# A change to a kernel

A Trainium2 kernel in Tile for eight cores. Each change is traced through the code before it is run; then its result is given, and at the end why.

## The inputs

From the reference program:

~~~python
kernel_name = 'mk_decoder_postln_d1_seqx_r8_2f1f39'
~~~

The reference program's inputs, by name, type and shape, before any split over the cores:

~~~text
x: bfloat16 [16, 64, 512]
ctx_4096: bfloat16 [16, 64, 512]
L0_attn_w_gate: bfloat16 [1376, 512]
L0_attn_w_up: bfloat16 [1376, 512]
L0_attn_w_down: bfloat16 [512, 1376]
L0_xattn_Wq: bfloat16 [512, 512]
L0_xattn_bq: bfloat16 [512]
L0_xattn_Wk: bfloat16 [512, 512]
L0_xattn_bk: bfloat16 [512]
L0_xattn_Wv: bfloat16 [512, 512]
L0_xattn_bv: bfloat16 [512]
L0_xattn_interference: bfloat16 [16, 4, 4]
L0_xattn_amp: bfloat16 [1]
L0_xattn_Wo: bfloat16 [512, 512]
L0_xattn_bo: bfloat16 [512]
L0_ffn_W_base: bfloat16 [512, 512]
L0_ffn_b_base: bfloat16 [512]
L0_ffn_W_router: bfloat16 [8, 512]
L0_ffn_lora_A: bfloat16 [8, 16, 512]
L0_ffn_lora_B: bfloat16 [8, 512, 16]
~~~

## The kernel

This version passes the check below. Lines that stand in the diff are not repeated here, as marked.

~~~python
from concourse import mybir
Alu = mybir.AluOpType
Act = mybir.ActivationFunctionType
AX = mybir.AxisListType
bf = mybir.dt.bfloat16
f16 = mybir.dt.float16
f32 = mybir.dt.float32
u16 = mybir.dt.uint16
CORES = ("core_a", "core_b", "hbm")
I = 1376
# ... lines 11 to 359 stand in the diff
~~~

## The check

Each version is built for the chip and then run in the instruction-level simulator with its race detector on. The run must end, and the outputs must be finite and agree with the reference within bounds. A version can fail by a data race, a semaphore race, a deadlock, NaN or inf, wrong values, a read of memory that it has not written, or a refusal by the build. The simulator fills memory that was never written with NaN and refuses most reads of bytes that still belong to an earlier tile. Tile gives a tile its slot at its first write; tiles of one tag take their slots in the order in which the code first writes them, while other ready work may be reordered; a deadlock over slots is found when the kernel is built.

## Change 1, to the kernel above

~~~diff
--- before.py
+++ after.py
@@ -11,349 +11,407 @@
 IP = 1408
 KEEP = 688
 EPS = 1e-5
-BIG = 1e30
 def input_shard_spec():
     return {"x": (CORES, None, None), "ctx_4096": (CORES, None, None)}
 def kernel(tc, ins, outs):
     nc = tc.nc
+    with (
+        tc.sbuf_pool(name="sb", bufs=1) as sb,
+        tc.psum_pool(name="ps", bufs=1) as ps,
+        tc.manual_schedule(),
+    ):
+        body(tc, nc, ins, outs, sb, ps)
+def body(tc, nc, ins, outs, sb, ps):
     x = ins["x"].rearrange("b s h -> (b s) h")
     ctx = ins["ctx_4096"].rearrange("b s h -> (b s) h")
     wg, wu, wd = ins["L0_attn_w_gate"], ins["L0_attn_w_up"], ins["L0_attn_w_down"]
     out = outs[0].rearrange("b s h -> (b s) h")
-    with (
-        tc.sbuf_pool(name="sb", bufs=1) as sb,
-        tc.psum_pool(name="ps", bufs=1) as ps,
-    ):
-        def mm_tile(name):
-            return ps.tile([128, 512], f32, name=name, tag="mm", bufs=3)
-        def sc_tile(name):
-            return ps.tile([128, 512], f32, name=name, tag="sc", bufs=3)
-        def tp_tile(name):
-            return ps.tile([128, 1024], bf, name=name, tag="tp", bufs=2)
-        xT = sb.tile([128, 4, 128], bf, name="xT")
-        nc.sync.dma_start(out=xT[:], in_=x, transpose=True)
-        blocks = ((0, 512), (512, 1024), (1024, I))
-        wgT = [sb.tile([128, 4, b - a], bf, name=f"wgT{i}") for i, (a, b) in enumerate(blocks)]
-        wuT = [sb.tile([128, 4, b - a], bf, name=f"wuT{i}") for i, (a, b) in enumerate(blocks)]
-        for i, (a, b) in enumerate(blocks):
-            nc.sync.dma_start(out=wgT[i][:], in_=wg[a:b, :], transpose=True)
-        inter = sb.tile([64, 4], bf, name="inter")
-        nc.scalar.dma_start(out=inter[:], in_=ins["L0_xattn_interference"].rearrange("h i j -> (h i) j"))
-        amp = sb.tile([1, 1], bf, name="amp")
-        nc.scalar.dma_start(out=amp[:], in_=ins["L0_xattn_amp"][:].unsqueeze(0))
-        b12 = sb.tile([12, 128], bf, name="b12")
-        for i, n in enumerate(("q", "k", "v")):
-            nc.scalar.dma_start(out=b12[4 * i:4 * i + 4, :], in_=ins[f"L0_xattn_b{n}"].rearrange("(c p) -> c p", p=128))
-        bo = sb.tile([1, 512], bf, name="bo")
-        nc.scalar.dma_start(out=bo[:], in_=ins["L0_xattn_bo"][:].unsqueeze(0))
-        bb = sb.tile([1, 512], bf, name="bb")
-        nc.scalar.dma_start(out=bb[:], in_=ins["L0_ffn_b_base"][:].unsqueeze(0))
-        wr = sb.tile([8, 512], bf, name="wr")
-        nc.scalar.dma_start(out=wr[:], in_=ins["L0_ffn_W_router"][:, :])
-        ctxT = sb.tile([128, 4, 128], bf, name="ctxT")
-        nc.sync.dma_start(out=ctxT[:], in_=ctx, transpose=True)
-        wn = {}
-        for n in "kvq":
-            wn[n] = sb.tile([128, 4, 512], bf, name=f"w{n}")
-        def load_nat(n):
-            nc.sync.dma_start(out=wn[n][:], in_=ins[f"L0_xattn_W{n}"].rearrange("(c p) i -> p c i", p=128))
-        load_nat("k")
-        for i, (a, b) in enumerate(blocks):
-            nc.sync.dma_start(out=wuT[i][:], in_=wu[a:b, :], transpose=True)
-        wdT = sb.tile([128, 11, 512], bf, name="wdT")
-        nc.sync.dma_start(out=wdT[:, 0:10, :], in_=wd[:, 0:1280], transpose=True)
-        nc.sync.dma_start(out=wdT[:, 10, :], in_=wd[:, I - 128:I], transpose=True)
-        load_nat("v")
-        load_nat("q")
-        woT = sb.tile([128, 4, 512], bf, name="woT")
-        nc.sync.dma_start(out=woT[:], in_=ins["L0_xattn_Wo"][:, :], transpose=True)
-        aT = sb.tile([128, 4, 128], bf, name="aT")
-        nc.sync.dma_start(out=aT[:], in_=ins["L0_ffn_lora_A"].rearrange("e r d -> (e r) d"), transpose=True)
-        lb = sb.tile([128, 4, 8, 16], bf, name="lb")
+    def mm_tile(name):
+        return ps.tile([128, 512], f32, name=name, tag="mm", bufs=2)
+    def sc_tile(name):
+        return ps.tile([128, 512], f32, name=name, tag="sc", bufs=4)
+    def tp_tile(name):
+        return ps.tile([128, 1024], bf, name=name, tag="tp", bufs=2)
+    V, S, P, T = nc.vector, nc.scalar, nc.gpsimd, nc.tensor
+    def t_load(name, src, shape):
+        t = sb.tile(shape, bf, name=name)
+        nc.sync.dma_start(out=t[:], in_=src, transpose=True)
+        return t
+    xT = t_load("xT", x, [128, 4, 128])
+    blocks = ((0, 512), (512, 1024), (1024, I))
+    wgT = [t_load(f"wgT{i}", wg[a:b, :], [128, 4, b - a]) for i, (a, b) in enumerate(blocks)]
+    bias = sb.tile([128, 5, 512], bf, name="bias")
+    V.memset(bias[:], 0.0)
+    scr = sb.tile([128, 8], f32, name="scr")
+    V.memset(scr[:], 0.0)
+    S.activation(scr[:, 0:1], scr[:, 1:2], Act.Silu)
+    inter = sb.tile([64, 4], bf, name="inter")
+    S.dma_start(out=inter[:], in_=ins["L0_xattn_interference"].rearrange("h i j -> (h i) j"))
+    inter16 = sb.tile([16, 16], bf, name="inter16")
+    S.dma_start(out=inter16[:], in_=ins["L0_xattn_interference"].rearrange("h i j -> h (i j)"))
+    amp = sb.tile([1, 1], bf, name="amp")
+    S.dma_start(out=amp[:], in_=ins["L0_xattn_amp"][:].unsqueeze(0))
+    for i, n in enumerate(("L0_xattn_bq", "L0_xattn_bk", "L0_xattn_bv", "L0_xattn_bo", "L0_ffn_b_base")):
+        S.dma_start(out=bias[0:1, i, :], in_=ins[n][:].unsqueeze(0))
+    wr = sb.tile([8, 512], bf, name="wr")
+    S.dma_start(out=wr[:], in_=ins["L0_ffn_W_router"][:, :])
+    wuT = [t_load(f"wuT{i}", wu[a:b, :], [128, 4, b - a]) for i, (a, b) in enumerate(blocks)]
+    wdT = sb.tile([128, 11, 512], bf, name="wdT")
+    nc.sync.dma_start(out=wdT[:, 0:10, :], in_=wd[:, 0:1280], transpose=True)
+    nc.sync.dma_start(out=wdT[:, 10, :], in_=wd[:, I - 128:I], transpose=True)
+    ctxT = t_load("ctxT", ctx, [128, 4, 128])
+    wkT = t_load("wkT", ins["L0_xattn_Wk"][:, :], [128, 4, 512])
+    wqT = t_load("wqT", ins["L0_xattn_Wq"][:, :], [128, 4, 512])
+    wvT = t_load("wvT", ins["L0_xattn_Wv"][:, :], [128, 4, 512])
+    woT = t_load("woT", ins["L0_xattn_Wo"][:, :], [128, 4, 512])
+    aT = t_load("aT", ins["L0_ffn_lora_A"].rearrange("e r d -> (e r) d"), [128, 4, 128])
+    lb = sb.tile([128, 4, 8, 16], bf, name="lb")
+    for c in range(4):
+        nc.sync.dma_start(out=lb[:, c], in_=ins["L0_ffn_lora_B"][:, 128 * c:128 * (c + 1), :].rearrange("e p r -> p e r"))
+    wbT = t_load("wbT", ins["L0_ffn_W_base"][:, :], [128, 4, 512])
+    ones = sb.tile([128, 128], bf, name="ones")
+    V.memset(ones[:], 1.0)
+    warm = mm_tile("warm")
+    for i in range(10):
+        T.matmul(warm[:, 0:128], ones[:], ones[:], start=True, stop=True)
+    def keep_warm(n, width=128):
+        for _ in range(n):
+            T.matmul(warm[:, 0:width], ones[:], ones[:, 0:width], start=True, stop=True)
+    ident = sb.tile([128, 128], bf, name="ident")
+    P.memset(ident[:], 0.0)
+    P.affine_select(ident[:], ident[:], pattern=[[-1, 128]], compare_op=Alu.not_equal, fill=1.0, base=0, channel_multiplier=1)
+    sel = sb.tile([64, 512], bf, name="sel")
+    P.memset(sel[:], 0.0)
+    P.affine_select(
+        sel[:].rearrange("p (c d i) -> p c d i", c=16, d=8), sel[:].rearrange("p (c d i) -> p c d i", c=16, d=8),
+        pattern=[[-4, 16], [0, 8], [-1, 4]], compare_op=Alu.not_equal, fill=1.0, base=0, channel_multiplier=1)
+    selh = sb.tile([16, 512], bf, name="selh")
+    P.memset(selh[:], 0.0)
+    P.affine_select(
+        selh[:].rearrange("p (c d) -> p c d", c=16), selh[:].rearrange("p (c d) -> p c d", c=16),
+        pattern=[[-1, 16], [0, 32]], compare_op=Alu.not_equal, fill=1.0, base=0, channel_multiplier=1)
+    mhalf = sb.tile([128, 1], f32, name="mhalf")
+    P.memset(mhalf[:], -0.5)
+    eye4 = sb.tile([128, 4, 4], f32, name="eye4")
+    P.memset(eye4[:], 0.0)
+    for j in range(4):
+        P.memset(eye4[:, j, j:j + 1], 1.0)
+    gains = sb.tile([128, 4], f32, name="gains")
+    for i, gain in enumerate((1.0, 0.75, 0.55, 0.4)):
+        P.memset(gains[:, i:i + 1], gain / 590.0)
+    mask4 = sb.tile([128, 4], f32, name="mask4")
+    V.tensor_reduce(mask4[:], ident[:].rearrange("p (g j) -> p j g", j=4), axis=AX.X, op=Alu.add)
+    bdm = sb.tile([128, 32], f32, name="bdm")
+    V.tensor_reduce(bdm[:], ident[:].rearrange("p (g j) -> p g j", j=4), axis=AX.X, op=Alu.add)
+    bdmx = sb.tile([128, 32, 4], bf, name="bdmx")
+    V.tensor_copy(bdmx[:], bdm[:].unsqueeze(2).to_broadcast([128, 32, 4]))
+    apr = sc_tile("apr")
+    for c in range(4):
+        T.matmul(apr[:, 4 * c:4 * c + 4], sel[:, 128 * c:128 * (c + 1)], inter[:], start=True, stop=True)
+    for c in range(4):
+        T.matmul(apr[:, 32 + 16 * c:48 + 16 * c], selh[:, 128 * c:128 * (c + 1)], inter16[:], start=True, stop=True)
+    T.matmul(apr[:, 16:17], ones[0:1, :], amp[:], start=True, stop=True)
+    asb = sb.tile([128, 1], f32, name="asb")
+    V.tensor_scalar(asb[:], apr[:, 16:17], 0.1, None, op0=Alu.mult)
+    rv = sb.tile([128, 4, 4], f32, name="rv")
+    V.scalar_tensor_tensor(rv[:], apr[:, 0:16].rearrange("p (c m) -> p c m", c=4), asb[:],
+                           mask4[:].unsqueeze(1).to_broadcast([128, 4, 4]), op0=Alu.mult, op1=Alu.add)
+    ra = sb.tile([128, 4, 4, 4], f32, name="ra")
+    V.scalar_tensor_tensor(ra[:], apr[:, 32:96].rearrange("p (c j m) -> p c j m", c=4, j=4), asb[:],
+                           eye4[:].unsqueeze(1).to_broadcast([128, 4, 4, 4]), op0=Alu.mult, op1=Alu.add)
+    tt = sb.tile([128, 4, 4, 4], bf, name="tt")
+    for m in range(4):
+        V.tensor_tensor(tt[:, m], ra[:, :, :, m], rv[:, :, m].unsqueeze(2).to_broadcast([128, 4, 4]), op=Alu.mult)
+    sm = sb.tile([128, 4, 4, 128], bf, name="sm")
+    for m in range(4):
+        P.tensor_tensor(sm[:, m].rearrange("p c (g j) -> p c g j", j=4),
+                        bdmx[:].unsqueeze(1).to_broadcast([128, 4, 32, 4]),
+                        tt[:, m].unsqueeze(2).to_broadcast([128, 4, 32, 4]), op=Alu.mult)
+    R = sb.tile([128, 4, 128], bf, name="R")
+    s16 = sb.tile([128, I], f16, name="s16")
+    ab = sb.tile([128, I], f16, name="ab")
+    cmp = sb.tile([128, I], f16, name="cmp")
+    junk = sb.tile([128, 512], f16, name="junk")
+    sums = sb.tile([128, 1], f32, name="sums")
+    def gate(i):
+        a, b = blocks[i]
+        hp = sc_tile(f"h{i}")
+        for k in range(4):
+            T.matmul(hp[:, 0:b - a], xT[:, k, :], wgT[i][:, k, :], start=(k == 0), stop=(k == 3))
+        S.activation(s16[:, a:b], hp[:, 0:b - a], Act.Silu)
+        V.tensor_scalar(ab[:, a:b].bitcast(u16), s16[:, a:b].bitcast(u16), 0x7FFF, None, op0=Alu.bitwise_and)
+    n_sc = [0]
+    def sc1(name):
+        n_sc[0] += 1
+        return sb.tile([128, 1], f32, name=f"{name}{n_sc[0]}")
+    def step(t, n, kt):
+        c = sc1("c")
+        V.tensor_scalar(cmp[:, 0:n], ab[:, 0:n], t[:], -float(n // 2), op0=Alu.is_gt, op1=Alu.add, accum_out=c[:])
+        t2 = sc1("t")
+        V.scalar_tensor_tensor(t2[:], c[:], kt, t[:], op0=Alu.mult, op1=Alu.add)
+        return t2
+    gate(0)
+    S.activation(junk[:], s16[:, 0:512], Act.Abs, accum_out=sums[:])
+    t = sc1("t")
+    V.tensor_scalar(t[:], sums[:], 0.75 / 512, None, op0=Alu.mult)
+    kt0 = sb.tile([128, 2], f32, name="kt0")
+    V.tensor_scalar(kt0[:, 0:1], sums[:], 0.75 / 512 / 220.0, None, op0=Alu.mult)
+    V.tensor_scalar(kt0[:, 1:2], sums[:], 0.75 / 512 / 440.0, None, op0=Alu.mult)
+    t = step(t, 512, kt0[:, 0:1])
+    t = step(t, 512, kt0[:, 0:1])
+    gate(1)
+    t = step(t, 1024, kt0[:, 1:2])
+    kt4 = sb.tile([128, 4], f32, name="kt4")
+    V.tensor_scalar(kt4[:], gains[:], t[:], None, op0=Alu.mult)
+    gate(2)
+    for i in range(4):
+        t = step(t, I, kt4[:, i:i + 1])
+    su = sb.tile([128, I], bf, name="su")
+    ub = sb.tile([128, I], bf, name="ub")
+    def up(i):
+        a, b = blocks[i]
+        u = sc_tile(f"u{i}")
+        for k in range(4):
+            T.matmul(u[:, 0:b - a], xT[:, k, :], wuT[i][:, k, :], start=(k == 0), stop=(k == 3))
+        S.copy(ub[:, a:b], u[:, 0:b - a])
+        P.tensor_tensor(su[:, a:b], s16[:, a:b], ub[:, a:b], op=Alu.mult)
+    g = sb.tile([128, IP], bf, name="g")
+    P.memset(g[:, 1280:1312], 0.0)
+    up(0)
+    P.tensor_tensor(R[:].rearrange("p c (g j) -> p c g j", j=4), bdmx[:].unsqueeze(1).to_broadcast([128, 4, 32, 4]),
+                    rv[:].unsqueeze(2).to_broadcast([128, 4, 32, 4]), op=Alu.mult)
+    up(1)
+    up(2)
+    vbd = [sb.tile([128, 16, 2, 2, 9], bf, name=f"vbd{b}") for b in range(2)]
+    for b in range(2):
+        P.memset(vbd[b][:], 0.0)
+        P.memset(vbd[b][0:64, :, :, 0, 8:9], 1.0)
+        P.memset(vbd[b][64:128, :, :, 1, 8:9], 1.0)
+    wrTp = tp_tile("wrTp")
+    for c in range(4):
+        T.transpose(wrTp[:, 8 * c:8 * c + 8], wr[:, 128 * c:128 * (c + 1)], ident[0:8, 0:8])
+    wrT = sb.tile([128, 4, 8], bf, name="wrT")
+    S.copy(wrT[:].rearrange("p c e -> p (c e)"), wrTp[:, 0:32])
+    segs = ((0, 512, 0), (512, 1024, 512), (1024, 1280, 1024), (1280, I, 1312))
+    for a, b, o in segs:
+        V.tensor_scalar(cmp[:, a:b], ab[:, a:b], t[:], None, op0=Alu.is_gt)
+        V.tensor_tensor(g[:, o:o + b - a], cmp[:, a:b], su[:, a:b], op=Alu.mult)
+    gT = sb.tile([128, 11, 128], bf, name="gT")
+    y1 = mm_tile("y1")
+    for c in range(4):
+        T.matmul(y1[:, 128 * c:128 * (c + 1)], xT[:, c, :], ident[:], start=(c == 0), stop=False, skip_group_check=True)
+    for q in range(3):
+        lo, hi = 4 * q, min(4 * q + 4, 11)
+        tp = tp_tile(f"gtp{q}")
+        for c in range(lo, hi):
+            T.transpose(tp[:, 128 * (c - lo):128 * (c - lo + 1)], g[:, 128 * c:128 * (c + 1)], ident[:])
+        S.copy(gT[:, lo:hi, :].rearrange("p c t -> p (c t)"), tp[:, 0:128 * (hi - lo)])
+    for c in range(11):
+        T.matmul(y1[:], gT[:, c, :], wdT[:, c, :], start=False, stop=(c == 10), skip_group_check=True)
+    def layernorm(y, dst, name):
+        st = sb.tile([128, 6], f32, name=f"st{name}")
+        V.bn_stats(st[:], y[:])
+        mv = sb.tile([128, 2], f32, name=f"mv{name}")
+        V.bn_aggr(mv[:], st[:])
+        rs = sb.tile([128, 1], f32, name=f"rs{name}")
+        P.scalar_tensor_tensor(rs[:], mv[:, 1:2], EPS, mhalf[:], op0=Alu.add, op1=Alu.pow)
+        nb = sb.tile([128, 1], f32, name=f"nb{name}")
+        V.tensor_scalar(nb[:], mv[:, 0:1], rs[:], -1.0, op0=Alu.mult, op1=Alu.mult)
+        V.tensor_scalar(dst[:, 0:256], y[:, 0:256], mv[:, 0:1], rs[:], op0=Alu.subtract, op1=Alu.mult)
+        S.activation(dst[:, 256:512], y[:, 256:512], Act.Identity, bias=nb[:], scale=rs[:])
+    def transpose4(src, dst, name):
+        tp = tp_tile(f"tp{name}")
         for c in range(4):
-            nc.sync.dma_start(out=lb[:, c], in_=ins["L0_ffn_lora_B"][:, 128 * c:128 * (c + 1), :].rearrange("e p r -> p e r"))
-        wbT = sb.tile([128, 4, 512], bf, name="wbT")
-        nc.sync.dma_start(out=wbT[:], in_=ins["L0_ffn_W_base"][:, :], transpose=True)
-        ident = sb.tile([128, 128], bf, name="ident")
-        nc.gpsimd.memset(ident[:], 0.0)
-        nc.gpsimd.affine_select(ident[:], ident[:], pattern=[[-1, 128]], compare_op=Alu.not_equal, fill=1.0, base=0, channel_multiplier=1)
-        sel = sb.tile([64, 512], bf, name="sel")
-        nc.gpsimd.memset(sel[:], 0.0)
-        nc.gpsimd.affine_select(
-            sel[:].rearrange("p (c d i) -> p c d i", c=16, d=8), sel[:].rearrange("p (c d i) -> p c d i", c=16, d=8),
-            pattern=[[-4, 16], [0, 8], [-1, 4]], compare_op=Alu.not_equal, fill=1.0, base=0, channel_multiplier=1)
-        ones = sb.tile([1, 128], bf, name="ones")
-        nc.vector.memset(ones[:], 1.0)
-        mhalf = sb.tile([128, 1], f32, name="mhalf")
-        nc.vector.memset(mhalf[:], -0.5)
-        mask4 = sb.tile([128, 4], f32, name="mask4")
-        nc.vector.tensor_reduce(mask4[:], ident[:].rearrange("p (g j) -> p j g", j=4), axis=AX.X, op=Alu.add)
-        bdm = sb.tile([128, 32], f32, name="bdm")
-        nc.vector.tensor_reduce(bdm[:], ident[:].rearrange("p (g j) -> p g j", j=4), axis=AX.X, op=Alu.add)
-        vbd = [sb.tile([128, 16, 2, 2, 9], bf, name=f"vbd{b}") for b in range(2)]
-        for b in range(2):
-            nc.gpsimd.memset(vbd[b][:], 0.0)
-            nc.gpsimd.memset(vbd[b][0:64, :, :, 0, 8:9], 1.0)
-            nc.gpsimd.memset(vbd[b][64:128, :, :, 1, 8:9], 1.0)
-        g = sb.tile([128, IP], bf, name="g")
-        nc.gpsimd.memset(g[:, 1280:1312], 0.0)
-        hp = [mm_tile(f"h{i}") for i in range(3)]
-        s16 = sb.tile([128, I], f16, name="s16")
-        ab = sb.tile([128, I], f16, name="ab")
-        junk = sb.tile([128, I], f16, name="junk")
-        sums = sb.tile([128, 4], f32, name="sums")
-        for i, (a, b) in enumerate(blocks):
-            for k in range(4):
-                nc.tensor.matmul(hp[i][:, 0:b - a], xT[:, k, :], wgT[i][:, k, :], start=(k == 0), stop=(k == 3))
-            nc.scalar.activation(s16[:, a:b], hp[i][:, 0:b - a], Act.Silu)
-            nc.scalar.activation(junk[:, a:b], s16[:, a:b], Act.Abs, accum_out=sums[:, i:i + 1])
-            nc.vector.tensor_scalar(ab[:, a:b].bitcast(u16), s16[:, a:b].bitcast(u16), 0x7FFF, None, op0=Alu.bitwise_and)
-        cnt_i = [0]
-        def sc1(name):
-            cnt_i[0] += 1
-            return sb.tile([128, 1], f32, name=f"{name}{cnt_i[0]}")
-        cmp = sb.tile([128, I], f16, name="cmp")
-        def search(t, n, target, D, gains, lo, hi):
-            for gain in gains:
-                kt = sc1("kt")
-                nc.vector.tensor_scalar(kt[:], t[:], gain / D, None, op0=Alu.mult)
-                c = sc1("c")
-                nc.vector.tensor_scalar(cmp[:, 0:n], ab[:, 0:n], t[:], -float(target), op0=Alu.is_gt, op1=Alu.add, accum_out=c[:])
-                a1, a2, lo2, hi2, tn, t2 = (sc1(s) for s in ("a", "b", "lo", "hi", "tn", "t"))
-                nc.vector.tensor_scalar(a1[:], c[:], 0.0, -BIG, op0=Alu.is_lt, op1=Alu.mult)
-                nc.vector.tensor_scalar(a2[:], c[:], 0.0, BIG, op0=Alu.is_gt, op1=Alu.mult)
-                nc.vector.scalar_tensor_tensor(tn[:], c[:], kt[:], t[:], op0=Alu.mult, op1=Alu.add)
-                nc.vector.scalar_tensor_tensor(lo2[:], a1[:], t[:], lo[:], op0=Alu.add, op1=Alu.max)
-                nc.vector.scalar_tensor_tensor(hi2[:], a2[:], t[:], hi[:], op0=Alu.add, op1=Alu.min)
-                nc.vector.tensor_scalar(t2[:], tn[:], lo2[:], hi2[:], op0=Alu.max, op1=Alu.min)
-                t, lo, hi = t2, lo2, hi2
-            return t
-        zero = sb.tile([128, 1], f32, name="zero")
-        nc.vector.memset(zero[:], 0.0)
-        inf = sb.tile([128, 1], f32, name="inf")
-        nc.vector.memset(inf[:], BIG)
-        t0 = sc1("t")
-        nc.vector.tensor_scalar(t0[:], sums[:, 0:1], 0.75 / 512, None, op0=Alu.mult)
-        t = search(t0, 512, 256, 220.0, (1.0, 1.0), zero, inf)
-        t = search(t, 1024, 512, 440.0, (1.0,), zero, inf)
-        hi0 = sc1("hi0")
-        nc.vector.tensor_scalar(hi0[:], sums[:, 0:1], sums[:, 1:2], sums[:, 2:3], op0=Alu.add, op1=Alu.add)
-        hi1 = sc1("hi1")
-        nc.vector.tensor_scalar(hi1[:], hi0[:], 2.001 / I, None, op0=Alu.mult)
-        t = search(t, I, KEEP, 590.0, (1.0, 0.75, 0.55, 0.4), zero, hi1)
-        su = sb.tile([128, I], bf, name="su")
-        ub = sb.tile([128, I], bf, name="ub")
-        for i, (a, b) in enumerate(blocks):
-            up = mm_tile(f"u{i}")
-            for k in range(4):
-                nc.tensor.matmul(up[:, 0:b - a], xT[:, k, :], wuT[i][:, k, :], start=(k == 0), stop=(k == 3))
-            nc.scalar.copy(ub[:, a:b], up[:, 0:b - a])
-            nc.gpsimd.tensor_tensor(su[:, a:b], s16[:, a:b], ub[:, a:b], op=Alu.mult)
-        apr = mm_tile("apr")
+            T.transpose(tp[:, 128 * c:128 * (c + 1)], src[:, 128 * c:128 * (c + 1)], ident[:])
+        d = dst[:].rearrange("p c t -> p (c t)")
+        V.tensor_copy(d[:, 0:256], tp[:, 0:256])
+        S.copy(d[:, 256:512], tp[:, 256:512])
+    x1 = sb.tile([128, 512], bf, name="x1")
+    layernorm(y1, x1, "1")
+    S.activation(scr[:, 2:3], scr[:, 1:2], Act.Exp)
+    kp = sc_tile("kp")
+    for c in range(4):
+        for k in range(4):
+            T.matmul(kp[:, 128 * c:128 * (c + 1)], wkT[:, k, 128 * c:128 * (c + 1)], ctxT[:, k, :], start=(k == 0), stop=False)
+        T.matmul(kp[:, 128 * c:128 * (c + 1)], bias[:, 1, 128 * c:128 * (c + 1)], ones[:], start=False, stop=True)
+    kpre = sb.tile([128, 4, 128], bf, name="kpre")
+    S.copy(kpre[:].rearrange("p c k -> p (c k)"), kp[:])
+    x1T = sb.tile([128, 4, 128], bf, name="x1T")
+    transpose4(x1, x1T, "x1")
+    k4 = sb.tile([128, 4, 4, 128], bf, name="k4")
+    for m in range(4):
+        k4p = sc_tile(f"k4p{m}")
         for c in range(4):
-            nc.tensor.matmul(apr[:, 4 * c:4 * c + 4], sel[:, 128 * c:128 * (c + 1)], inter[:], start=True, stop=True)
-        nc.tensor.matmul(apr[:, 16:17], ones[:], amp[:], start=True, stop=True)
-        arow = sb.tile([128, 17], f32, name="arow")
-        nc.vector.tensor_copy(arow[:], apr[:, 0:17])
-        arow2 = sb.tile([128, 16], f32, name="arow2")
-        nc.vector.tensor_scalar(arow2[:], arow[:, 0:16], arow[:, 16:17], 0.1, op0=Alu.mult, op1=Alu.mult)
-        R = sb.tile([128, 4, 128], bf, name="R")
-        rtmp = sb.tile([128, 4, 128], f32, name="rtmp")
+            T.matmul(k4p[:, 128 * c:128 * (c + 1)], sm[:, m, c, :], kpre[:, c, :], start=True, stop=True)
+        if m % 2:
+            S.copy(k4[:, m].rearrange("p c k -> p (c k)"), k4p[:])
+        else:
+            V.tensor_copy(k4[:, m].rearrange("p c k -> p (c k)"), k4p[:])
+    qp = mm_tile("qp")
+    qT = sb.tile([128, 4, 128], bf, name="qT")
+    qd = qT[:].rearrange("p c t -> p (c t)")
+    for c in range(4):
+        T.matmul(qp[:, 128 * c:128 * (c + 1)], bias[:, 0, 128 * c:128 * (c + 1)], ones[:], start=True, stop=False)
+        for k in range(4):
+            T.matmul(qp[:, 128 * c:128 * (c + 1)], wqT[:, k, 128 * c:128 * (c + 1)], x1T[:, k, :], start=False, stop=(k == 3))
+        if c == 1:
+            V.tensor_copy(qd[:, 0:256], qp[:, 0:256])
+    S.copy(qd[:, 256:512], qp[:, 256:512])
+    osb = sb.tile([128, 512], bf, name="osb")
+    oT = sb.tile([128, 4, 128], bf, name="oT")
+    pT = [sb.tile([128, 4, 128], bf, name=f"pT{i}") for i in range(8)]
+    scs, ps_, avs, tps = {}, {}, {}, {}
+    def scores(cp, rs_):
+        for r in rs_:
+            scs[4 * cp + r] = sc_tile(f"sc{cp}{r}")
+        for c2 in range(2):
+            c = 2 * cp + c2
+            for b in range(2):
+                for r in rs_:
+                    pr = slice(32 * r, 32 * r + 32)
+                    T.matmul(
+                        scs[4 * cp + r][64 * b:64 * b + 64, 256 * c2:256 * c2 + 256],
+                        qT[pr, c, 64 * b:64 * b + 64], k4[pr, :, c, 64 * b:64 * b + 64],
+                        start=(c2 == 0), stop=False, skip_group_check=True, tile_position=(32 * r, 64 * b))
+    def maxes(i):
+        mx = sb.tile([128, 8], bf, name=f"mx{i}")
+        V.tensor_reduce(mx[:], scs[i][:].rearrange("p (s k) -> p s k", k=64), axis=AX.X, op=Alu.max, negate=True)
+        T.matmul(scs[i][:], ident[:], mx[:].unsqueeze(2).to_broadcast([128, 8, 64]), start=False, stop=True, skip_group_check=True)
+        p = sb.tile([128, 512], bf, name=f"p{i}")
+        S.activation(p[:], scs[i][:], Act.Exp, scale=8.0 ** -0.5)
+        ps_[i] = p
+    def ptrans(i):
+        tp = tp_tile(f"ptp{i}")
+        for j in range(4):
+            T.transpose(tp[:, 128 * j:128 * (j + 1)], ps_[i][:, 128 * j:128 * (j + 1)], ident[:])
+        d = pT[i][:].rearrange("p i t -> p (i t)")
+        V.tensor_copy(d[:, 0:256], tp[:, 0:256])
+        S.copy(d[:, 256:512], tp[:, 256:512])
+    def av_mm(i):
+        cp, r = divmod(i, 4)
+        if r == 0:
+            avs[cp] = mm_tile(f"av{cp}")
+        for c2 in range(2):
+            for mp in range(2):
+                h = 4 * c2 + r
+                for b in range(2):
+                    T.matmul(
+                        avs[cp][64 * b:64 * b + 64, 36 * h + 18 * mp:36 * h + 18 * mp + 18],
+                        pT[i][:, 2 * c2 + mp, 64 * b:64 * b + 64],
+                        vbd[b][:, 8 * cp + h, mp].rearrange("p j d -> p (j d)"), start=True, stop=True)
+    def normalise(cp):
+        avv = avs[cp][:, 0:288].rearrange("p (h m d) -> p h m d", h=8, m=4)
+        ri = sb.tile([128, 8, 4], f32, name=f"ri{cp}")
+        V.reciprocal(ri[:], avv[:, :, :, 8])
+        V.tensor_tensor(
+            osb[:, 256 * cp:256 * (cp + 1)].rearrange("p (h d m) -> p h m d", h=8, d=8),
+            avv[:, :, :, 0:8], ri[:].unsqueeze(3).to_broadcast([128, 8, 4, 8]), op=Alu.mult)
+        tp = tp_tile(f"otp{cp}")
+        for c2 in range(2):
+            c = 2 * cp + c2
+            T.transpose(tp[:, 128 * c2:128 * (c2 + 1)], osb[:, 128 * c:128 * (c + 1)], ident[:])
+        S.copy(oT[:, 2 * cp:2 * cp + 2, :].rearrange("p c t -> p (c t)"), tp[:, 0:256])
+    scores(0, (0, 1, 2, 3))
+    vps = mm_tile("vps")
+    for c in range(4):
+        for k in range(4):
+            T.matmul(vps[:, 128 * c:128 * (c + 1)], wvT[:, k, 128 * c:128 * (c + 1)], ctxT[:, k, :], start=(k == 0), stop=False)
+        T.matmul(vps[:, 128 * c:128 * (c + 1)], bias[:, 2, 128 * c:128 * (c + 1)], ones[:], start=False, stop=True)
+    vT = sb.tile([128, 4, 2, 2, 64], bf, name="vT")
+    maxes(0)
+    for j in range(2):
+        S.copy(vT[:, :, :, j, :], vps[:].rearrange("p (c b k) -> p c b k", c=4, b=2))
+    maxes(1)
+    for b in range(2):
+        vp = mm_tile(f"vp{b}")
         for c in range(4):
-            nc.gpsimd.tensor_tensor(
-                rtmp[:, c].rearrange("p (g j) -> p g j", j=4),
-                bdm[:].unsqueeze(2).to_broadcast([128, 32, 4]),
-                arow2[:, 4 * c:4 * c + 4].unsqueeze(1).to_broadcast([128, 32, 4]), op=Alu.mult)
-            nc.gpsimd.tensor_tensor(R[:, c], rtmp[:, c], ident[:], op=Alu.add)
-        bTp = tp_tile("bTp")
-        nc.tensor.transpose(bTp[:, 0:12], b12[:], ident[0:12, 0:12])
-        bT = sb.tile([128, 12], bf, name="bT")
-        nc.vector.tensor_copy(bT[:], bTp[:, 0:12])
-        brow = {}
-        for i, n in enumerate(("q", "k", "v")):
-            bp = mm_tile(f"bp{n}")
-            for c in range(4):
-                nc.tensor.matmul(bp[0:1, 128 * c:128 * (c + 1)], bT[:, 4 * i + c:4 * i + c + 1], R[:, c, :], start=True, stop=True)
-            brow[n] = sb.tile([1, 512], bf, name=f"brow{n}")
-            nc.scalar.copy(brow[n][:], bp[0:1, :])
-        weT = {}
-        for n in "kvq":
-            weT[n] = sb.tile([128, 4, 512], bf, name=f"weT{n}")
-            for k in range(4):
-                wp = mm_tile(f"wp{n}{k}")
-                for c in range(4):
-                    nc.tensor.matmul(wp[:, 128 * c:128 * (c + 1)], wn[n][:, c, 128 * k:128 * (k + 1)], R[:, c, :], start=True, stop=True)
-                nc.scalar.copy(weT[n][:, k, :], wp[:])
-        kp = mm_tile("kp")
-        for c in range(4):
-            for k in range(4):
-                nc.tensor.matmul(kp[:, 128 * c:128 * (c + 1)], weT["k"][:, k, 128 * c:128 * (c + 1)], ctxT[:, k, :], start=(k == 0), stop=False)
-            nc.tensor.matmul(kp[:, 128 * c:128 * (c + 1)], brow["k"][:, 128 * c:128 * (c + 1)], ones[:], start=False, stop=True)
-        k4 = sb.tile([128, 4, 4, 128], bf, name="k4")
-        for m in range(4):
-            nc.scalar.activation(k4[:, m].rearrange("p c k -> p (c k)"), kp[:], Act.Copy, scale=mask4[:, m:m + 1])
-        cdup = sb.tile([128, 4, 2, 2, 64], bf, name="cdup")
+            T.matmul(vp[:, 128 * c:128 * (c + 1)], vT[:, c, b].rearrange("p j k -> p (j k)"), R[:, c, :], start=True, stop=True)
         for j in range(2):
-            nc.gpsimd.tensor_copy(cdup[:, :, :, j, :], ctxT[:].rearrange("p c (b k) -> p c b k", b=2))
-        for b in range(2):
-            vp = mm_tile(f"vp{b}")
-            for k in range(4):
-                nc.tensor.matmul(vp[:], cdup[:, k, b].rearrange("p j k -> p (j k)"), weT["v"][:, k, :], start=(k == 0), stop=False)
-            nc.tensor.matmul(vp[:], ones[:], brow["v"][:], start=False, stop=True)
-            for j in range(2):
-                pj = slice(64 * j, 64 * (j + 1))
-                src = vp[pj, :].rearrange("p (h d n j) -> p h n j d", h=16, d=8, n=2, j=2)[:, :, :, j, :]
-                nc.scalar.copy(vbd[b][pj, :, :, j, 0:8], src)
-        segs = ((0, 512, 0), (512, 1024, 512), (1024, 1280, 1024), (1280, I, 1312))
-        for a, b, o in segs:
-            nc.vector.tensor_scalar(cmp[:, a:b], ab[:, a:b], t[:], None, op0=Alu.is_gt)
-            nc.vector.tensor_tensor(g[:, o:o + b - a], cmp[:, a:b], su[:, a:b], op=Alu.mult)
-        gT = sb.tile([128, 11, 128], bf, name="gT")
-        y1 = mm_tile("y1")
-        for c in range(4):
-            nc.tensor.matmul(y1[:, 128 * c:128 * (c + 1)], xT[:, c, :], ident[:], start=(c == 0), stop=False, skip_group_check=True)
-        for q in range(3):
-            lo, hi = 4 * q, min(4 * q + 4, 11)
-            tp = tp_tile(f"gtp{q}")
-            for c in range(lo, hi):
-                nc.tensor.transpose(tp[:, 128 * (c - lo):128 * (c - lo + 1)], g[:, 128 * c:128 * (c + 1)], ident[:])
-            nc.scalar.copy(gT[:, lo:hi, :].rearrange("p c t -> p (c t)"), tp[:, 0:128 * (hi - lo)])
-        for c in range(11):
-            nc.tensor.matmul(y1[:], gT[:, c, :], wdT[:, c, :], start=False, stop=(c == 10), skip_group_check=True)
-        def layernorm(y, dst, name):
-            st = sb.tile([128, 6], f32, name=f"st{name}")
-            nc.vector.bn_stats(st[:], y[:])
-            mv = sb.tile([128, 2], f32, name=f"mv{name}")
-            nc.vector.bn_aggr(mv[:], st[:])
-            ve = sb.tile([128, 1], f32, name=f"ve{name}")
-            nc.vector.tensor_scalar(ve[:], mv[:, 1:2], EPS, None, op0=Alu.add)
-            rs = sb.tile([128, 1], f32, name=f"rs{name}")
-            nc.gpsimd.tensor_tensor(rs[:], ve[:], mhalf[:], op=Alu.pow)
-            nb = sb.tile([128, 1], f32, name=f"nb{name}")
-            nc.vector.tensor_scalar(nb[:], mv[:, 0:1], rs[:], -1.0, op0=Alu.mult, op1=Alu.mult)
-            nc.vector.tensor_scalar(dst[:, 0:256], y[:, 0:256], mv[:, 0:1], rs[:], op0=Alu.subtract, op1=Alu.mult)
-            nc.scalar.activation(dst[:, 256:512], y[:, 256:512], Act.Identity, bias=nb[:], scale=rs[:])
-        def transpose4(src, dst, name):
-            tp = tp_tile(f"tp{name}")
-            for c in range(4):
-                nc.tensor.transpose(tp[:, 128 * c:128 * (c + 1)], src[:, 128 * c:128 * (c + 1)], ident[:])
-            d = dst[:].rearrange("p c t -> p (c t)")
-            nc.vector.tensor_copy(d[:, 0:256], tp[:, 0:256])
-            nc.scalar.copy(d[:, 256:512], tp[:, 256:512])
-        x1 = sb.tile([128, 512], bf, name="x1")
-        layernorm(y1, x1, "1")
-        x1T = sb.tile([128, 4, 128], bf, name="x1T")
-        transpose4(x1, x1T, "x1")
-        qp = mm_tile("qp")
-        for c in range(4):
-            for k in range(4):
-                nc.tensor.matmul(qp[:, 128 * c:128 * (c + 1)], weT["q"][:, k, 128 * c:128 * (c + 1)], x1T[:, k, :], start=(k == 0), stop=False)
-            nc.tensor.matmul(qp[:, 128 * c:128 * (c + 1)], brow["q"][:, 128 * c:128 * (c + 1)], ones[:], start=False, stop=True)
-        qT = sb.tile([128, 4, 128], bf, name="qT")
-        qd = qT[:].rearrange("p c t -> p (c t)")
-        nc.vector.tensor_copy(qd[:, 0:256], qp[:, 0:256])
-        nc.scalar.copy(qd[:, 256:512], qp[:, 256:512])
-        osb = sb.tile([128, 512], bf, name="osb")
-        oT = sb.tile([128, 4, 128], bf, name="oT")
-        for cp in range(2):
-            av = mm_tile(f"av{cp}")
-            for r in range(4):
-                pr = slice(32 * r, 32 * r + 32)
-                sc = sc_tile(f"sc{cp}{r}")
-                for b in range(2):
-                    for c2 in range(2):
-                        c = 2 * cp + c2
-                        nc.tensor.matmul(
-                            sc[64 * b:64 * b + 64, 256 * c2:256 * c2 + 256],
-                            qT[pr, c, 64 * b:64 * b + 64], k4[pr, :, c, 64 * b:64 * b + 64],
-                            start=(c2 == 0), stop=False, skip_group_check=True, tile_position=(32 * r, 64 * b))
-                mx = sb.tile([128, 8], bf, name="mx", tag="mx", bufs=3)
-                nc.vector.tensor_reduce(mx[:], sc[:].rearrange("p (s k) -> p s k", k=64), axis=AX.X, op=Alu.max, negate=True)
-                nc.tensor.matmul(sc[:], ident[:], mx[:].unsqueeze(2).to_broadcast([128, 8, 64]), start=False, stop=True, skip_group_check=True)
-                p = sb.tile([128, 512], bf, name="p", tag="p", bufs=3)
-                nc.scalar.activation(p[:], sc[:], Act.Exp, scale=8.0 ** -0.5)
-                tp = tp_tile("ptp")
-                for i in range(4):
-                    nc.tensor.transpose(tp[:, 128 * i:128 * (i + 1)], p[:, 128 * i:128 * (i + 1)], ident[:])
-                pT = sb.tile([128, 4, 128], bf, name="pT", tag="pT", bufs=3)
-                nc.vector.tensor_copy(pT[:].rearrange("p i t -> p (i t)"), tp[:, 0:512])
-                for c2 in range(2):
-                    for mp in range(2):
-                        h = 4 * c2 + r
-                        for b in range(2):
-                            nc.tensor.matmul(
-                                av[64 * b:64 * b + 64, 36 * h + 18 * mp:36 * h + 18 * mp + 18],
-                                pT[:, 2 * c2 + mp, 64 * b:64 * b + 64],
-                                vbd[b][:, 8 * cp + h, mp].rearrange("p j d -> p (j d)"), start=True, stop=True)
-            avv = av[:, 0:288].rearrange("p (h m d) -> p h m d", h=8, m=4)
-            ri = sb.tile([128, 8, 4], f32, name=f"ri{cp}")
-            nc.vector.reciprocal(ri[:], avv[:, :, :, 8])
-            nc.vector.tensor_tensor(
-                osb[:, 256 * cp:256 * (cp + 1)].rearrange("p (h d m) -> p h m d", h=8, d=8),
-                avv[:, :, :, 0:8], ri[:].unsqueeze(3).to_broadcast([128, 8, 4, 8]), op=Alu.mult)
-            tp = tp_tile(f"otp{cp}")
-            for c2 in range(2):
-                c = 2 * cp + c2
-                nc.tensor.transpose(tp[:, 128 * c2:128 * (c2 + 1)], osb[:, 128 * c:128 * (c + 1)], ident[:])
-            nc.scalar.copy(oT[:, 2 * cp:2 * cp + 2, :].rearrange("p c t -> p (c t)"), tp[:, 0:256])
-        y2 = mm_tile("y2")
-        for c in range(4):
-            nc.tensor.matmul(y2[:, 128 * c:128 * (c + 1)], x1T[:, c, :], ident[:], start=(c == 0), stop=False, skip_group_check=True)
-        nc.tensor.matmul(y2[:], ones[:], bo[:], start=False, stop=False, skip_group_check=True)
-        for c in range(4):
-            nc.tensor.matmul(y2[:], oT[:, c, :], woT[:, c, :], start=False, stop=(c == 3), skip_group_check=True)
-        x2 = sb.tile([128, 512], bf, name="x2")
-        layernorm(y2, x2, "2")
-        x2T = sb.tile([128, 4, 128], bf, name="x2T")
-        transpose4(x2, x2T, "x2")
-        wrTp = tp_tile("wrTp")
-        for c in range(4):
-            nc.tensor.transpose(wrTp[:, 8 * c:8 * c + 8], wr[:, 128 * c:128 * (c + 1)], ident[0:8, 0:8])
-        wrT = sb.tile([128, 4, 8], bf, name="wrT")
-        nc.scalar.copy(wrT[:].rearrange("p c e -> p (c e)"), wrTp[:, 0:32])
-        lbTp = tp_tile("lbTp")
-        for c in range(4):
-            nc.tensor.transpose(lbTp[:, 128 * c:128 * (c + 1)], lb[:, c].rearrange("p e r -> p (e r)"), ident[:])
-        lbT = sb.tile([128, 512], bf, name="lbT")
-        nc.scalar.mul(lbT[:], lbTp[:, 0:512], 2.0)
-        lg = sc_tile("lg")
-        for c in range(4):
-            nc.tensor.matmul(lg[:, 0:8], x2T[:, c, :], wrT[:, c, :], start=(c == 0), stop=(c == 3))
-        hh = sc_tile("hh")
-        for c in range(4):
-            nc.tensor.matmul(hh[:, 0:128], x2T[:, c, :], aT[:, c, :], start=(c == 0), stop=(c == 3))
-        y3 = mm_tile("y3")
-        for c in range(4):
-            nc.tensor.matmul(y3[:, 128 * c:128 * (c + 1)], x2T[:, c, :], ident[:], start=(c == 0), stop=False, skip_group_check=True)
-        nc.tensor.matmul(y3[:], ones[:], bb[:], start=False, stop=False, skip_group_check=True)
-        for c in range(4):
-            nc.tensor.matmul(y3[:], x2T[:, c, :], wbT[:, c, :], start=False, stop=False, skip_group_check=True)
-        m8 = sb.tile([128, 8], f32, name="m8")
-        nc.vector.max(m8[:], lg[:, 0:8])
-        ld = sb.tile([128, 8], f32, name="ld")
-        nc.vector.tensor_scalar(ld[:], lg[:, 0:8], m8[:, 0:1], None, op0=Alu.subtract)
-        ex = sb.tile([128, 8], f32, name="ex")
-        nc.scalar.activation(ex[:], ld[:], Act.Exp)
-        wun = sb.tile([128, 8], f32, name="wun")
-        den = sb.tile([128, 1], f32, name="den")
-        nc.vector.scalar_tensor_tensor(wun[:], lg[:, 0:8], m8[:, 1:2], ex[:], op0=Alu.is_ge, op1=Alu.mult, accum_out=den[:])
-        rden = sb.tile([128, 1], f32, name="rden")
-        nc.vector.reciprocal(rden[:], den[:])
-        wgt = sb.tile([128, 8], f32, name="wgt")
-        nc.vector.tensor_scalar(wgt[:], wun[:], rden[:], None, op0=Alu.mult)
-        hw = sb.tile([128, 128], bf, name="hw")
-        nc.vector.tensor_tensor(hw[:].rearrange("p (e r) -> p e r", r=16), hh[:, 0:128].rearrange("p (e r) -> p e r", r=16),
-                                wgt[:].unsqueeze(2).to_broadcast([128, 8, 16]), op=Alu.mult)
-        hwTp = tp_tile("hwTp")
-        nc.tensor.transpose(hwTp[:, 0:128], hw[:], ident[:])
-        hwT = sb.tile([128, 128], bf, name="hwT")
-        nc.vector.tensor_copy(hwT[:], hwTp[:, 0:128])
-        nc.tensor.matmul(y3[:], hwT[:], lbT[:], start=False, stop=True, skip_group_check=True)
-        x3 = sb.tile([128, 512], bf, name="x3")
-        layernorm(y3, x3, "3")
-        every = sb.tile([128, 8, 512], bf, name="every")
-        with tc.collective(replica_groups=[list(range(8))], shared_outs=[every[:]], sems=1) as cc:
-            (recv,) = cc.sems
-            cc.remote_dma_broadcast_einops(every[:], x3[:], remote_sem=recv, repeat="R p f -> S p R f")
-            cc.wait_inc(recv, 16, acquire=[every[:]])
-        nc.sync.dma_start(out=out.rearrange("(r p) f -> p r f", p=128), in_=every[:])
+            pj = slice(64 * j, 64 * (j + 1))
+            src = vp[pj, :].rearrange("p (h d n j) -> p h n j d", h=16, d=8, n=2, j=2)[:, :, :, j, :]
+            if j:
+                S.copy(vbd[b][pj, :, :, j, 0:8], src)
+            else:
+                V.tensor_copy(vbd[b][pj, :, :, j, 0:8], src)
+    ptrans(0)
+    maxes(2)
+    ptrans(1)
+    av_mm(0)
+    maxes(3)
+    scores(1, (0, 1))
+    ptrans(2)
+    av_mm(1)
+    maxes(4)
+    ptrans(3)
+    scores(1, (2, 3))
+    av_mm(2)
+    maxes(5)
+    av_mm(3)
+    ptrans(4)
+    maxes(6)
+    ptrans(5)
+    normalise(0)
+    av_mm(4)
+    maxes(7)
+    av_mm(5)
+    ptrans(6)
+    y2 = mm_tile("y2")
+    for c in range(4):
+        T.matmul(y2[:, 128 * c:128 * (c + 1)], x1T[:, c, :], ident[:], start=(c == 0), stop=False, skip_group_check=True)
+    T.matmul(y2[:], ones[:], bias[:, 3, :], start=False, stop=False, skip_group_check=True)
+    ptrans(7)
+    av_mm(6)
+    for c in range(2):
+        T.matmul(y2[:], oT[:, c, :], woT[:, c, :], start=False, stop=False, skip_group_check=True)
+    av_mm(7)
+    lbTp = tp_tile("lbTp")
+    for c in range(4):
+        T.transpose(lbTp[:, 128 * c:128 * (c + 1)], lb[:, c].rearrange("p e r -> p (e r)"), ident[:])
+    lbT = sb.tile([128, 512], bf, name="lbT")
+    S.mul(lbT[:], lbTp[:, 0:512], 2.0)
+    normalise(1)
+    for c in range(2, 4):
+        T.matmul(y2[:], oT[:, c, :], woT[:, c, :], start=False, stop=(c == 3), skip_group_check=True)
+    x2 = sb.tile([128, 512], bf, name="x2")
+    layernorm(y2, x2, "2")
+    x2T = sb.tile([128, 4, 128], bf, name="x2T")
+    transpose4(x2, x2T, "x2")
+    lg = sc_tile("lg")
+    for c in range(4):
+        T.matmul(lg[:, 0:8], x2T[:, c, :], wrT[:, c, :], start=(c == 0), stop=(c == 3))
+    hh = sc_tile("hh")
+    for c in range(4):
+        T.matmul(hh[:, 0:128], x2T[:, c, :], aT[:, c, :], start=(c == 0), stop=(c == 3))
+    y3 = mm_tile("y3")
+    for c in range(4):
+        T.matmul(y3[:, 128 * c:128 * (c + 1)], x2T[:, c, :], ident[:], start=(c == 0), stop=False, skip_group_check=True)
+    T.matmul(y3[:], ones[:], bias[:, 4, :], start=False, stop=False, skip_group_check=True)
+    for c in range(4):
+        T.matmul(y3[:], x2T[:, c, :], wbT[:, c, :], start=False, stop=False, skip_group_check=True)
+    m8 = sb.tile([128, 8], f32, name="m8")
+    V.max(m8[:], lg[:, 0:8])
+    ld = sb.tile([128, 8], f32, name="ld")
+    V.tensor_scalar(ld[:], lg[:, 0:8], m8[:, 0:1], None, op0=Alu.subtract)
+    ex = sb.tile([128, 8], f32, name="ex")
+    S.activation(ex[:], ld[:], Act.Exp)
+    wun = sb.tile([128, 8], f32, name="wun")
+    den = sb.tile([128, 1], f32, name="den")
+    V.scalar_tensor_tensor(wun[:], lg[:, 0:8], m8[:, 1:2], ex[:], op0=Alu.is_ge, op1=Alu.mult, accum_out=den[:])
+    rden = sb.tile([128, 1], f32, name="rden")
+    V.reciprocal(rden[:], den[:])
+    hw = sb.tile([128, 128], bf, name="hw")
+    V.scalar_tensor_tensor(hw[:].rearrange("p (e r) -> p e r", r=16), hh[:, 0:128].rearrange("p (e r) -> p e r", r=16), rden[:],
+                           wun[:].unsqueeze(2).to_broadcast([128, 8, 16]), op0=Alu.mult, op1=Alu.mult)
+    hwTp = tp_tile("hwTp")
+    T.transpose(hwTp[:, 0:128], hw[:], ident[:])
+    hwT = sb.tile([128, 128], bf, name="hwT")
+    V.tensor_copy(hwT[:], hwTp[:, 0:128])
+    T.matmul(y3[:], hwT[:], lbT[:], start=False, stop=True, skip_group_check=True)
+    x3 = sb.tile([128, 512], bf, name="x3")
+    layernorm(y3, x3, "3")
+    every = sb.tile([128, 8, 512], bf, name="every")
+    with tc.collective(replica_groups=[list(range(8))], shared_outs=[every[:]], sems=1) as cc:
+        (recv,) = cc.sems
+        cc.remote_dma_broadcast_einops(every[:], x3[:], remote_sem=recv, repeat="R p f -> S p R f")
+        cc.wait_inc(recv, 16, acquire=[every[:]])
+    nc.sync.dma_start(out=out.rearrange("(r p) f -> p r f", p=128), in_=every[:])
~~~

### Trace

1. Hunks in order.
   - `BIG` goes; the body moves into `body(...)` under an added `tc.manual_schedule()`.
   - PSUM tags: `mm` 3→2, `sc` 3→4, `tp` 2.
   - `bias` [128,5,512] replaces `b12`, `bo`, `bb`; `ones` grows to [128,128]; `scr`, `inter16`, `warm` are new.
   - `selh`, `eye4`, `gains`, `bdmx`, `rv`, `ra`, `tt`, `sm` are new; `R` is built from `rv`.
   - The threshold search loses its lo/hi clamps; `gate` and `step` interleave.
   - q, k, v weights load transposed; the head mixing moves from the weights to `sm` and `R`.
   - Layernorm uses a Pool `scalar_tensor_tensor`.
   - Attention splits into `scores`, `maxes`, `ptrans`, `av_mm`, `normalise`, software-pipelined; `mx`, `p`, `pT` are now one tile per index.
   - The tail uses `bias[:, 3]`, `bias[:, 4]`, and folds `rden` into `hw`.

2. PSUM capacity: 2+4+2 = 8 tiles; 512 f32 and 1024 bf16 are both 2 KiB, so 8 banks exactly. It fits.

3. Can the `mm` tag with two slots deadlock? First writes: warm A, y1 B, qp A, vps B, vp0 A, vp1 B, av0 A, av1 B, y2 A, y3 B. `warm` is never read and `keep_warm` is never called, so A frees after ten matmuls. qp's two copies precede vp0; vps needs y1's layernorm, which is earlier. vp1's copies into `vbd` stand before `av_mm(4)`, where av1 is first written; `normalise(0)` stands before y2; `normalise(1)` before y3. Every release lies earlier in the code than the write that needs it.

4. The `sc` tag: apr, h0, h1, h2, then u0 takes apr's slot after the `ra` read; u1, u2, kp follow, then k4p0–3, then sc0–3. `scores(1, (0, 1))` needs sc0 and sc1: `maxes(0)` and `maxes(1)` end with the Exp read earlier. `scores(1, (2, 3))` needs sc2, sc3: `maxes(2)`, `maxes(3)` are earlier. lg and hh reuse sc4, sc5 after `maxes(4)`, `maxes(5)`. Each `tp` tile is evacuated directly after its transposes. All dependencies, slots included, point backward in code order, so per-engine code order gives no cycle.

5. Do the reordered score loops lose a partial sum? For r=0, b=0, c2=0 writes columns 0:256 of partitions 0:64 with `start`, clearing that bank's bits there; later c2=1 writes 256:512 with no start and finds bits clear, hence overwrites. b=1 uses other quadrants. The Trainium skill's PSUM page gives exactly this rule. Each r uses its own bank, so different row tiles of these score matmuls never share one bank. `maxes` then adds the negated maximum to set bits. The arithmetic survives.

6. Does `V.tensor_copy(qd[:, 0:256], qp[:, 0:256])` collide with T going on to c=2 in the same bank? Two engines on one bank × quadrant would be an error in raw code. Here Tile tracks a bank overlap within one tensor and serializes the two engines; c=2 then waits. Its `start=True` clears bits only, and each c is a complete group of five matmuls. The same tracking orders the V and S halves of `ptrans`, `transpose4` and layernorm.

7. Bias bytes: `V.memset(bias[:], 0.0)` writes all 128 rows, then five DMAs write row 0; the overlap orders them. `bias[:, 1, 128c:128c+128]` against all-one `ones` sums one real row and 127 zeros: the bias per output channel. For y2, `ones` as stationary gives bias row 3 on every token. No unwritten row is read.

8. Is `rv` the old mixing matrix? `sel` picks inter[h,i,:] for channel 32h+4d+i, and `asb` is 0.1·amp, so rv[p,c,m] is identity at (i,m) plus 0.1·amp·inter. R is `bdmx` times it: the previous ident plus the block term. `apr` columns 0:16, 16 and 32:96 are the only ones read, all written; several `start=True` writes leave other columns' data alone.

9. k path: `selh` row h covers 32 channels, so apr[:, 32+16c+4j+m] = inter[h,j,m]; `ra` is T[j,m] and tt[m] = T[j,m]·T[i,m] at row i. `sm[m]` transposed times `kpre` gives T[j,m]·Σ T[i,m]k_i in channel j. Its dot product with unmixed q is Σ T[j,m]q_j · Σ T[i,m]k_i, equal to the old masked product. `wkT[:, k]` is W transposed, so kp = W·ctx plus bias before mixing, matching the old R on both weight and bias. qp has its bias first with `start=True`, then four accumulations.

10. v path: vps [channel, token] is copied twice into `vT` [128,4,2,2,64]; vT[:,c,b] flattened is 64 tokens twice; times R[:,c,:] gives token-by-mixed-channel in 128 columns. j=0 lands on partitions 0:64, j=1 on 64:128, as `vbd` wants. The `vbd` memsets on P precede these copies under tracked overlap, and the ones column 8 is untouched.

11. Search: the first t is 0.75·mean|s| over 512, with targets 256, 512, 688, as before. `kt0` is t0/220 and t0/440, `kt4` is gain·t/590; the earlier code scaled by the current t. At a count error of 20 on 512, the move is about 9% of t, a contracting Newton step. The clamps were only guards for outlying rows; with seven steps the final error should stay around a few elements near the threshold. A value fault is possible on an odd row but no line forces it.

12. Operand legality: Pool touches only SBUF in `sm`, `R`, `su`, `rs`; `rs` reads `mv` and `mhalf`. Pool previously did pow by `tensor_tensor`; whether its `scalar_tensor_tensor` accepts pow the Trainium skill does not say. That is the main build doubt. V instructions with PSUM take one PSUM tensor each: `rv` (apr plus mask4), `ra`, `hw` (hh plus wun). Access patterns stay within three free dims.

13. Tail: `hw` = hh·rden·wun is the old wgt product. All q, k, v, o, base weight transposes go on the sync queue alone, so no second transposing stream appears; the collective lines are unchanged and the out DMA follows `wait_inc`.

14. Weighing: no certain fault stands. The riskiest new access is the mid-group qp copy on a bank T goes on writing, closed by Tile's same-bank serialization; slot order under two `mm` buffers closes by step 3. Residual doubt is the Pool pow form, the unclamped search and the unseen semantics of `manual_schedule`. The forecast is a pass.

Verdict before the run: it passes the check (chance of passing: 77 in 100).

### Result

The version was refused by the build.

~~~text
ValueError: I-381: Engine Pool is invalid for TensorScalarPtr instruction. Must be DVE. A scalar_tensor_tensor runs only on the Vector engine (DVE), and the compiler refuses the program. Use nc.vector.scalar_tensor_tensor
~~~

## Trying a fix

Step 12 named this as the main build doubt: the Pool form of `scalar_tensor_tensor` that fills `rs` in `layernorm`. The message refuses it as a TensorScalarPtr instruction, which must be DVE. It is the only such call on `P`, reached by all three layernorms.

~~~diff
--- before.py
+++ after.py
@@ -215,5 +215,7 @@
         V.bn_aggr(mv[:], st[:])
         rs = sb.tile([128, 1], f32, name=f"rs{name}")
-        P.scalar_tensor_tensor(rs[:], mv[:, 1:2], EPS, mhalf[:], op0=Alu.add, op1=Alu.pow)
+        ve = sb.tile([128, 1], f32, name=f"ve{name}")
+        V.tensor_scalar(ve[:], mv[:, 1:2], EPS, None, op0=Alu.add)
+        P.tensor_tensor(rs[:], ve[:], mhalf[:], op=Alu.pow)
         nb = sb.tile([128, 1], f32, name=f"nb{name}")
         V.tensor_scalar(nb[:], mv[:, 0:1], rs[:], -1.0, op0=Alu.mult, op1=Alu.mult)
~~~

The two replacing instructions are the pair that the passing kernel used: the add of `EPS` on Vector, then pow by `tensor_tensor` on Pool. Three `ve` tiles hold four bytes each per partition, and every new dependency points backward in code order. No other Pool call has the refused form. What remains is whatever the build stop hid: the unclamped search on an odd row, the new Pool broadcasts, and the fixed order under `manual_schedule`. Chance of passing: 80 in 100.

The patched version passed the check.

The pass confirms that the refused instruction was the fault and that no second one stood behind it for this check; the patched version was not run on a chip. The patch cures the fault for the check. It gives up only the fusion of the `EPS` add with the pow, and adds one small tile per layernorm. The code shows no other place to mend: the remaining `scalar_tensor_tensor` calls are all on `V`.

## Why change 1 failed

The rule that decides the case comes from the build's message: a `scalar_tensor_tensor` belongs to the Vector engine, whatever ALU operations it carries. Before the change, these lines kept to it by splitting the work: `nc.vector.tensor_scalar` added `EPS` into `ve`, and `nc.gpsimd.tensor_tensor` took the power with `mhalf`.

On a chip. The build refuses this version, so no program exists and nothing reaches a chip.

The trace in hindsight. Step 12 reached the exact instruction, but put its doubt on whether the form takes `pow`. Pool already ran `pow` as a `tensor_tensor`; what was new on that engine was the instruction form. The diff showed it: the removed lines had every `scalar_tensor_tensor` on `nc.vector`, and this computation split over two engines. Step 14 kept the doubt as residual, called the qp copy the riskiest new access, and forecast a pass.

Step 14's "mid-group qp copy" contradicts step 6: the copy at `c == 1` follows two complete groups, in a bank that T goes on writing.

Step 12's "Access patterns stay within three free dims" was not enumerated. `avv[:, :, :, 0:8]` and `vT[:, :, :, j, :]` have exactly three, while `P.memset(vbd[b][:], 0.0)` is indexed with four. Those four are contiguous, and the kernel before the change has the same memset.

To carry over. When a change fuses instructions or moves one to another engine, check that the resulting instruction form, not just its ALU op, is legal there; a `scalar_tensor_tensor` on `nc.gpsimd` is refused by the build.
